# Synchronisation of the Vector engine's router-logit read with the Scalar engine's value activation in the attention stage

A Trainium2 kernel in raw Bass, reviewed for correctness before it was run.

## The reference

~~~python
import numpy as np
import jax
import jax.numpy as jnp
def _softmax(x, axis=-1):
    return jax.nn.softmax(x, axis=axis)
def _gelu(x):
    return jax.nn.gelu(x, approximate=True)
def _silu(x):
    return jax.nn.silu(x)
def _sigmoid(x):
    return jax.nn.sigmoid(x)
def _layernorm(x, axis=-1, eps=1e-05):
    m = jnp.mean(x, axis=axis, keepdims=True)
    v = jnp.var(x, axis=axis, keepdims=True)
    return (x - m) / jnp.sqrt(v + eps)
def _scatter_add(tgt, idx, src, axis=0):
    return tgt.at[idx].add(src)
def _segment_sum(src, seg, n):
    return jax.ops.segment_sum(src, seg, n)
kernel_name = 'mk_conv_attn_hybrid_d2_conv_nhwc768_r4_7c8586'
def setup_inputs(seed: int=0):
    np.random.seed(seed)
    _w = jnp.asarray
    def _rec_inputs():
        import jax
        import jax.numpy as jnp
        _gk = jax.random.key(seed)
        x = -4.65e-05 + 0.9999 * jax.random.normal(jax.random.fold_in(_gk, 1), (16, 16, 16, 192), jnp.float32)
        return x
    x = _rec_inputs()
    def _L0_conv_setup():
        import jax, jax.numpy as jnp
        import numpy as np
        P = 3
        def dct_basis(n, dtype):
            k = jnp.arange(n, dtype=dtype)[:, None]
            i = jnp.arange(n, dtype=dtype)[None, :]
            C = jnp.cos(jnp.pi / n * (i + 0.5) * k)
            scale = jnp.where(k == 0, 1.0 / np.sqrt(n), np.sqrt(2.0 / n)).astype(dtype)
            return C * scale
        key = jax.random.key(seed)
        kf, kw = jax.random.split(key)
        B, H, W, D = (16, 16, 16, 192)
        f = jax.random.normal(kf, (B, H, W, D), dtype=jnp.float32)
        W1 = jax.random.normal(kw, (D, D), dtype=jnp.float32) * 0.02
        b1 = jnp.zeros((D,), dtype=jnp.float32)
        return {'f': f, 'W1': W1, 'b1': b1}
    _L0_conv_all = _L0_conv_setup()
    _L0_conv_in = {k: v for k, v in _L0_conv_all.items() if k in ('W1', 'b1')}
    del _L0_conv_all
    def _L1_attn_setup():
        import jax, jax.numpy as jnp
        import numpy as np
        EPS = 1e-05
        def _layernorm(x, w, b):
            mu = jnp.mean(x, axis=-1, keepdims=True)
            var = jnp.mean(jnp.square(x - mu), axis=-1, keepdims=True)
            return (x - mu) * jax.lax.rsqrt(var + EPS) * w + b
        key = jax.random.key(seed)
        ks = jax.random.split(key, 8)
        B, S, D = (4, 512, 192)
        H = int(2.0 * D)
        QK = 32
        s = lambda fan_in: 1.0 / np.sqrt(fan_in)
        return {'x': jax.random.normal(ks[0], (B, S, D), dtype=jnp.float32), 'ln_w': jnp.ones((D,), jnp.float32), 'ln_b': jnp.zeros((D,), jnp.float32), 'W_hidden': jax.random.normal(ks[1], (H * 2, D), jnp.float32) * s(D), 'b_hidden': jnp.zeros((H * 2,), jnp.float32), 'W_qk': jax.random.normal(ks[2], (QK, D), jnp.float32) * s(D), 'b_qk': jnp.zeros((QK,), jnp.float32), 'gamma': jax.random.normal(ks[3], (2, QK), jnp.float32) * 0.02, 'beta': jnp.zeros((2, QK), jnp.float32), 'W_out': jax.random.normal(ks[4], (D, H), jnp.float32) * s(H), 'b_out': jnp.zeros((D,), jnp.float32)}
    _L1_attn_all = _L1_attn_setup()
    _L1_attn_in = {k: v for k, v in _L1_attn_all.items() if k in ('ln_w', 'ln_b', 'W_hidden', 'b_hidden', 'W_qk', 'b_qk', 'gamma', 'beta', 'W_out', 'b_out')}
    del _L1_attn_all
    def _L1_ffn_setup():
        import jax, jax.numpy as jnp
        import numpy as np
        B, S, H, F, E, TOP_K = (4, 512, 192, 768, 8, 2)
        key = jax.random.key(seed)
        ks = jax.random.split(key, 6)
        x = jax.random.normal(ks[0], (B, S, H), dtype=jnp.float32)
        Wr = jax.random.normal(ks[1], (E, H), dtype=jnp.float32) * 0.02
        Wi = jax.random.normal(ks[2], (E, F, H), dtype=jnp.float32) * 0.02
        bi = jnp.zeros((E, F), dtype=jnp.float32)
        Wo = jax.random.normal(ks[3], (E, H, F), dtype=jnp.float32) * 0.02
        bo = jnp.zeros((E, H), dtype=jnp.float32)
        return {'x': x, 'Wr': Wr, 'Wi': Wi, 'bi': bi, 'Wo': Wo, 'bo': bo}
    _L1_ffn_all = _L1_ffn_setup()
    _L1_ffn_in = {k: v for k, v in _L1_ffn_all.items() if k in ('Wr', 'Wi', 'bi', 'Wo', 'bo')}
    del _L1_ffn_all
    return {'x': x, 'L0_conv_W1': _L0_conv_in['W1'], 'L0_conv_b1': _L0_conv_in['b1'], 'L1_attn_ln_w': _L1_attn_in['ln_w'], 'L1_attn_ln_b': _L1_attn_in['ln_b'], 'L1_attn_W_hidden': _L1_attn_in['W_hidden'], 'L1_attn_b_hidden': _L1_attn_in['b_hidden'], 'L1_attn_W_qk': _L1_attn_in['W_qk'], 'L1_attn_b_qk': _L1_attn_in['b_qk'], 'L1_attn_gamma': _L1_attn_in['gamma'], 'L1_attn_beta': _L1_attn_in['beta'], 'L1_attn_W_out': _L1_attn_in['W_out'], 'L1_attn_b_out': _L1_attn_in['b_out'], 'L1_ffn_Wr': _L1_ffn_in['Wr'], 'L1_ffn_Wi': _L1_ffn_in['Wi'], 'L1_ffn_bi': _L1_ffn_in['bi'], 'L1_ffn_Wo': _L1_ffn_in['Wo'], 'L1_ffn_bo': _L1_ffn_in['bo']}
def reference(x, L0_conv_W1, L0_conv_b1, L1_attn_ln_w, L1_attn_ln_b, L1_attn_W_hidden, L1_attn_b_hidden, L1_attn_W_qk, L1_attn_b_qk, L1_attn_gamma, L1_attn_beta, L1_attn_W_out, L1_attn_b_out, L1_ffn_Wr, L1_ffn_Wi, L1_ffn_bi, L1_ffn_Wo, L1_ffn_bo):
    import jax
    import jax.numpy as jnp
    def _L0_conv_ref(f, W1, b1):
        import jax, jax.numpy as jnp
        import numpy as np
        P = 3
        def dct_basis(n, dtype):
            k = jnp.arange(n, dtype=dtype)[:, None]
            i = jnp.arange(n, dtype=dtype)[None, :]
            C = jnp.cos(jnp.pi / n * (i + 0.5) * k)
            scale = jnp.where(k == 0, 1.0 / np.sqrt(n), np.sqrt(2.0 / n)).astype(dtype)
            return C * scale
        B, H, W, D = f.shape
        Hp = (H + P - 1) // P * P
        Wp = (W + P - 1) // P * P
        if Hp != H or Wp != W:
            f = jnp.pad(f, ((0, 0), (0, Hp - H), (0, Wp - W), (0, 0)), mode='edge')
        C = dct_basis(P, f.dtype)
        x = f.reshape(B, Hp // P, P, Wp // P, P, D).transpose(0, 1, 3, 2, 4, 5)
        x = jnp.einsum('ap,bhwpqd->bhwaqd', C, x)
        x = jnp.einsum('bhwaqd,cq->bhwacd', x, C)
        x = jax.nn.gelu(jnp.einsum('...i,oi->...o', x, W1) + b1, approximate=False)
        x = jnp.einsum('pa,bhwpqd->bhwaqd', C, x)
        x = jnp.einsum('bhwaqd,qc->bhwacd', x, C)
        out = x.transpose(0, 1, 3, 2, 4, 5).reshape(B, Hp, Wp, D)
        return out[:, :H, :W, :]
    def _L1_attn_ref(x, ln_w, ln_b, W_hidden, b_hidden, W_qk, b_qk, gamma, beta, W_out, b_out):
        import jax, jax.numpy as jnp
        import numpy as np
        EPS = 1e-05
        def _layernorm(x, w, b):
            mu = jnp.mean(x, axis=-1, keepdims=True)
            var = jnp.mean(jnp.square(x - mu), axis=-1, keepdims=True)
            return (x - mu) * jax.lax.rsqrt(var + EPS) * w + b
        seq_len = x.shape[-2]
        normed = _layernorm(x, ln_w, ln_b)
        hg = jax.nn.silu(jnp.einsum('bsd,hd->bsh', normed, W_hidden) + b_hidden)
        v, gate = jnp.split(hg, 2, axis=-1)
        Z = jax.nn.silu(jnp.einsum('bsd,qd->bsq', normed, W_qk) + b_qk)
        q = Z * gamma[0] + beta[0]
        k = Z * gamma[1] + beta[1]
        sim = jnp.einsum('bid,bjd->bij', q, k) / seq_len
        A = jnp.square(jax.nn.relu(sim))
        V = jnp.einsum('bij,bjd->bid', A, v) * gate
        out = jnp.einsum('bih,dh->bid', V, W_out) + b_out
        return out + x
    def _L1_ffn_ref(x, Wr, Wi, bi, Wo, bo):
        import jax, jax.numpy as jnp
        import numpy as np
        B, S, H, F, E, TOP_K = (4, 512, 192, 768, 8, 2)
        xf = x.reshape(-1, x.shape[-1])
        router_logits = jnp.einsum('th,eh->te', xf, Wr)
        topk_vals, topk_idx = jax.lax.top_k(router_logits, TOP_K)
        routing_weights = jax.nn.softmax(topk_vals, axis=-1)
        h = jnp.einsum('th,efh->etf', xf, Wi) + bi[:, None, :]
        h = jax.nn.gelu(h, approximate=False)
        expert_out = jnp.einsum('etf,ehf->eth', h, Wo) + bo[:, None, :]
        expert_out = jnp.transpose(expert_out, (1, 0, 2))
        gathered = jnp.take_along_axis(expert_out, topk_idx[:, :, None], axis=1)
        out = jnp.einsum('tk,tkh->th', routing_weights, gathered)
        return out.reshape(x.shape)
    def _gn(v, G=32, eps=1e-05):
        B_, H_, W_, C_ = v.shape
        g = v.reshape(B_, H_, W_, G, C_ // G)
        m = jnp.mean(g, axis=(1, 2, 4), keepdims=True)
        s = jnp.var(g, axis=(1, 2, 4), keepdims=True)
        return ((g - m) / jnp.sqrt(s + eps)).reshape(v.shape)
    def _ln_c(v, eps=1e-06):
        m = jnp.mean(v, axis=-1, keepdims=True)
        s = jnp.var(v, axis=-1, keepdims=True)
        return (v - m) / jnp.sqrt(s + eps)
    def _ln_t(v, eps=1e-05):
        m = jnp.mean(v, axis=-1, keepdims=True)
        s = jnp.var(v, axis=-1, keepdims=True)
        return (v - m) / jnp.sqrt(s + eps)
    def _to_tokens(v):
        B_, H_, W_, C_ = v.shape
        return v.reshape(B_, H_ * W_, C_)
    def _from_tokens(t, like):
        return t.reshape(like.shape)
    x = x + _L0_conv_ref(_gn(x), L0_conv_W1, L0_conv_b1)
    t = _to_tokens(x)
    t = t + _L1_attn_ref(_ln_t(t), L1_attn_ln_w, L1_attn_ln_b, L1_attn_W_hidden, L1_attn_b_hidden, L1_attn_W_qk, L1_attn_b_qk, L1_attn_gamma, L1_attn_beta, L1_attn_W_out, L1_attn_b_out)
    t = t + _L1_ffn_ref(_ln_t(t), L1_ffn_Wr, L1_ffn_Wi, L1_ffn_bi, L1_ffn_Wo, L1_ffn_bo)
    x = _from_tokens(t, x)
    return x
_drawn_inputs = setup_inputs
def setup_inputs(seed=0):
    import zlib
    import numpy as np
    out = dict(_drawn_inputs(seed))
    spreads = {'L0_conv_b1': (0.0, 0.1),
     'L1_attn_ln_w': (1.0, 0.6),
     'L1_attn_ln_b': (0.0, 0.8),
     'L1_attn_b_hidden': (0.0, 0.8),
     'L1_attn_b_qk': (0.0, 0.8),
     'L1_attn_beta': (0.0, 0.8),
     'L1_attn_b_out': (0.0, 2.0),
     'L1_ffn_bi': (0.0, 2.0),
     'L1_ffn_bo': (0.0, 2.0)}
    factors = {'L1_attn_W_hidden': 8.0,
     'L1_attn_W_qk': 8.0,
     'L1_attn_gamma': 8.0,
     'L1_attn_W_out': 8.0,
     'L1_ffn_Wr': 28.674,
     'L1_ffn_Wi': 37.293,
     'L1_ffn_Wo': 24.685}
    for name, (base, spread) in spreads.items():
        noise = np.random.default_rng([zlib.crc32(name.encode()), seed]).standard_normal(out[name].shape)
        drawn = base * np.exp(spread * noise) if base else spread * noise
        out[name] = jnp.asarray(drawn.astype(out[name].dtype))
    for name, factor in factors.items():
        out[name] = (out[name] * factor).astype(out[name].dtype)
    return out
~~~

## The kernel before

This version failed with a data race:

~~~text
PsumBankConflict: PSUM bank conflict (core 0): Activation READ(ps) and the earlier DVE READ(ps) both use PSUM bank 2, partitions 0-31, and nothing orders them: the earlier instruction is DVE instruction #389 and engine Activation is only synchronized with DVE instructions through #380. Two engines may not access one 2048-byte PSUM bank within the same 32-partition quadrant at the same time, reads included and whether or not their bytes overlap (here partitions 0-127 on DVE and 0-127 on Activation): the bank is one single-ported RAM per partition and the hardware does not arbitrate. On trn2 the NEFF runs to completion and NRT reports TRAINIUM_NC_ERROR_TYPE_PSUM_COLLISION (NRT_EXEC_COMPLETED_WITH_ERR, code 1004), a colliding read can return corrupted data and a colliding Activation or DVE write is mostly dropped; measured for every pairing of a PE write, an Activation read or write and a DVE read or write in one block, clean across quadrants and across banks. Order the two with a semaphore wait, or put them on different banks. (neuron-cc's scheduler fences such pairs, in a pass concourse does not run; Tile serializes the accesses to each PSUM bank.)
[cut]
~~~

Parts that the change does not touch are left out, as marked.

~~~python
from contextlib import ExitStack
import numpy as np
import concourse.bass as bass
from concourse import mybir
IMAGES, SIDE, D = 16, 16, 192
TOKENS = IMAGES * SIDE * SIDE
SEQ = SIDE * SIDE
P = 128
HALVES = SEQ // P
GROUPS = 32
GC = D // GROUPS
BLOCK = 3
BROWS = -(-SIDE // BLOCK)
FCH = 2 * BROWS * BLOCK * BLOCK
NFC = BROWS // 2
KC = 96
NKC = D // KC
HID = 2 * D
QK = 32
EXPERTS, FF = 8, 768
FCHUNKS = FF // P
KA = P
KB = D - P
BIAS_HI, BIAS_LO = KB, 96
KBB = BIAS_LO + 1
VR = HID + EXPERTS
SLICE = VR + HID
OUT_W = D + EXPERTS
assert 2 * KB == P and BIAS_LO > BIAS_HI
REGION = TOKENS + P
SPARE = EXPERTS * REGION
ID, WEIGHT, DATA = 0, 1, 2
ROW = DATA + D
WIDE = D + KB
ROWS_P = TOKENS // P
TWO = 2 * P
HALF_TILES = (2 * TOKENS + EXPERTS * (P - 1)) // P
PAIRS = (HALF_TILES - EXPERTS) // 2
SINGLES = HALF_TILES - 2 * PAIRS
MOE_TILES = PAIRS + SINGLES
assert TWO == SEQ and PAIRS % 2 == 1 and SINGLES >= EXPERTS
MAX_PAIRS = TOKENS // TWO
FIRST_TILES = 3
assert FIRST_TILES % 2 == 1 and FIRST_TILES < PAIRS
assert 2 * (TOKENS - 2 * SEQ) - EXPERTS * (TWO - 1) > FIRST_TILES * TWO
LN_EPS = 1e-5
SCALED = IMAGES - 4
X_GROUPS = (1, 1, 2, 4, 8)
assert sum(X_GROUPS) == IMAGES
_WIDTHS = [("ident", P), ("ones", P), ("before", P), ("fwd0", 2 * FCH), ("fwd1", 2 * FCH),
# ... lines 51 to 54 left out
CONST_AT, CONST_W = {}, 0
# ... lines 56 to 140 left out
def build(nc, x, consts, w1, b1, ln_w, ln_b, w_hid, w_qk, b_hid, b_qk, b_i, gamma, beta, w_out, w_out_t, b_out, b_col, w_r,
          w_i, w_o, b_o, out):
    f32, f32r, i32, bf16 = mybir.dt.float32, mybir.dt.float32r, mybir.dt.int32, mybir.dt.bfloat16
    ALU, ACT, AX = mybir.AluOpType, mybir.ActivationFunctionType, mybir.AxisListType
    ds = bass.ds
    lists = nc.dram_tensor("lists", (SPARE + TWO, ROW), f32, kind="Internal").ap()
    ctx = ExitStack()
    with ctx:
        def sb(name, shape, dt=f32):
            return ctx.enter_context(nc.sbuf_tensor(name, shape, dt))
        def sem(name):
            return ctx.enter_context(nc.semaphore(name))
# ... lines 153 to 157 left out
        X = sb("X", [P, IMAGES * HALVES, D])
# ... lines 159 to 259 left out
        LATE = 3
# ... lines 261 to 285 left out
        ps = ctx.enter_context(nc.psum_tensor("ps", [P, 8, 512], f32))
# ... lines 287 to 327 left out
        normed_done, nT_ps, nT_done, z_ps, z_done, qk_done = (
            sem(n) for n in ("normed_done", "nT_ps", "nT_done", "z_ps", "z_done", "qk_done"))
        v_ps, v_done, sim_ps, sim_done, attn_done, gate_ps, gate_done = (
            sem(n) for n in ("v_ps", "v_done", "sim_ps", "sim_done", "attn_done", "gate_ps", "gate_done"))
        av_ps, gated_done, out_ps, base_done, t2_done = (
            sem(n) for n in ("av_ps", "gated_done", "out_ps", "base_done", "t2_done"))
# ... lines 334 to 353 left out
        CONV = dict(first=-4, last=IMAGES, ahead=4, behind=1, unroll=2, parity=True)
        ATTN = dict(first=-1, last=IMAGES, ahead=2, behind=1, unroll=2)
        MOE = dict(first=-1, last=MOE_TILES, ahead=1, behind=1, unroll=2, parity=True, upto=PAIRS)
# ... lines 357 to 548 left out
        def _(act):
# ... lines 550 to 601 left out
            def attn_step(i):
# ... lines 603 to 610 left out
                if not absent(i):
                    act.wait_ge(v_ps, i + 1)
                    act.activation(v_sb[:, :, :], ps_v, ACT.Silu).then_inc(v_done, 1)
                if not absent(i):
                    act.wait_ge(sim_ps, i + 1)
# ... lines 616 to 672 left out
        def _(dve):
            chain = Chain(dve, dve_self)
            INV_GROUP = 1.0 / (SEQ * GC)
# ... lines 676 to 726 left out
                    dve.wait_ge(gsum_done, i + 4)
                    wait(dve, xc_done, i + 3)
                    dve.tensor_scalar(gmean[:, :], ps_gsum, INV_GROUP, None, ALU.mult).then_inc(gmean_done, 1)
                if isinstance(i, int) and i == IMAGES:
                    low_parts(0)
                if not absent(i - 1):
                    dve.wait_ge(conv_ps, i)
                    dve.tensor_tensor(X[:, tiles(i - 1), :], X[:, tiles(i - 1), :], ps_conv,
                                      ALU.add).then_inc(conv_read, 1)
                if not absent(i + 2):
                    dve.wait_ge(gsq_done, i + 3)
                    dve.tensor_scalar(gneg[:, :], ps_gsq, -0.5 * INV_GROUP, -0.5 * LN_EPS, ALU.mult, ALU.add)
                    chain.link(dve.tensor_scalar(gvar[:, :], ps_gsq, INV_GROUP, LN_EPS, ALU.mult, ALU.add))
                    wait(dve, xn_done, i + 2)
                    chain.mark(dve.tensor_scalar(grs[:, :].bitcast(i32), gvar[:, :].bitcast(i32), -0.5,
                                                 float(0x5F3759DF), ALU.mult, ALU.add))
                if not absent(i - 1):
                    wait_alone(dve, conv_read, i, ld_const)
                    dve.bn_stats(stats[:, 0, :], X[:, ds((i - 1) * HALVES, 1), :])
                if not absent(i + 2):
                    chain.wait()
                    chain.mark(dve.tensor_tensor(newton[:, :], gneg[:, :], grs[:, :], ALU.mult))
                if not absent(i - 1):
                    dve.bn_stats(stats[:, 1, :], X[:, ds((i - 1) * HALVES + 1, 1), :])
                if not absent(i + 2):
                    chain.wait()
                    chain.mark(dve.tensor_tensor(newton[:, :], newton[:, :], grs[:, :], ALU.mult))
                if not absent(i + 4):
                    first = 0
                    for group, images in zip(ld_x, X_GROUPS):
                        if not isinstance(i, int) or first <= i + 4 < first + images:
                            dve.wait_ge(group, 16)
                        first += images
                    wait(dve, gsum_done, i + 4)
                    dve.tensor_reduce(gsum[:, :], grouped(X[:, tiles(i + 4), :]).rearrange("p t g c -> p g t c"),
                                      AX.XY, ALU.add).then_inc(gsum_in, 1)
                if not absent(i + 2):
                    chain.wait()
                    chain.mark(dve.scalar_tensor_tensor(grs[:, :], newton[:, :], 1.5, grs[:, :], ALU.add, ALU.mult))
                if not absent(i - 1):
                    dve.drain()
                    for t in range(HALVES):
                        last = dve.bn_aggr(mom[:, t, :], stats[:, t, :])
                    chain.mark(last)
                if not absent(i + 2):
                    chain.wait()
                    chain.mark(dve.tensor_tensor(newton[:, :], gneg[:, :], grs[:, :], ALU.mult))
                if not absent(i - 1):
                    chain.wait()
                    chain.mark(dve.tensor_copy(moments[:, tiles(i - 1), :], mom[:, :, :]))
                if not absent(i + 2):
                    chain.wait()
                    chain.link(dve.tensor_tensor(newton[:, :], newton[:, :], grs[:, :], ALU.mult))
                    chain.mark(dve.scalar_tensor_tensor(grs[:, :], newton[:, :], 1.5, grs[:, :], ALU.add, ALU.mult))
                if not absent(i + 3):
                    dve.wait_ge(sq_done, i + 4)
                    wait(dve, gsq_done, i + 3)
                    dve.tensor_reduce(gsq[:, :], grouped(xsq[:, :, :]).rearrange("p t g c -> p g t c"),
                                      AX.XY, ALU.add).then_inc(gsq_in, 1)
                if not absent(i + 2):
                    chain.wait()
                    chain.link(dve.tensor_tensor(newton[:, :], gneg[:, :], grs[:, :], ALU.mult))
                    chain.link(dve.tensor_tensor(newton[:, :], newton[:, :], grs[:, :], ALU.mult))
                    dve.scalar_tensor_tensor(grs[:, :], newton[:, :], 1.5, grs[:, :], ALU.add,
                                             ALU.mult).then_inc(grs_done, 1)
                elif not absent(i - 1):
                    chain.wait()
            def first_scales(lo, hi):
                mean, var, rs = moments[:, lo:hi, 0], moments[:, lo:hi, 1], rs1[:, lo:hi]
                v, neg, work = ln_var[:, lo:hi], ln_neg[:, lo:hi], ln_work[:, lo:hi]
                dve.tensor_scalar(neg, var, -0.5, -0.5 * LN_EPS, ALU.mult, ALU.add)
                chain.link(dve.tensor_scalar(v, var, LN_EPS, None, ALU.add))
                chain.link(rsqrt(rs, v, neg, work))
                chain.mark(dve.tensor_scalar(r_scale[:, lo:hi], rs, 1.0, None, ALU.add))
                chain.link(dve.tensor_tensor(a_scale[:, lo:hi], v, rs, ALU.mult))
                chain.link(dve.tensor_tensor(a_scale[:, lo:hi], a_scale[:, lo:hi], r_scale[:, lo:hi], ALU.mult))
                dve.scalar_tensor_tensor(r_bias[:, lo:hi], mean, -1.0, rs, ALU.mult, ALU.mult)
            def second_scales(lo, hi):
                mean, var, rs = moments[:, lo:hi, 0], moments[:, lo:hi, 1], rs1[:, lo:hi]
                v, neg, work = ln_var[:, lo:hi], ln_neg[:, lo:hi], ln_work[:, lo:hi]
                ns, nb = n_scale[:, lo:hi], n_bias[:, lo:hi]
                chain.link(dve.tensor_tensor(work, var, rs, ALU.mult))
                chain.link(dve.tensor_tensor(work, work, rs, ALU.mult))
                dve.tensor_scalar(neg, work, -0.5, -0.5 * LN_EPS, ALU.mult, ALU.add)
                chain.link(dve.tensor_scalar(v, work, LN_EPS, None, ALU.add))
                chain.link(dve.tensor_tensor(a_scale[:, lo:hi], a_scale[:, lo:hi], v, ALU.mult))
                chain.link(rsqrt(ns, v, neg, work))
                chain.link(dve.tensor_tensor(a_scale[:, lo:hi], a_scale[:, lo:hi], ns, ALU.mult))
                chain.link(dve.tensor_tensor(ns, ns, rs, ALU.mult))
                dve.scalar_tensor_tensor(nb, mean, -1.0, ns, ALU.mult, ALU.mult).then_inc(scales_done, 1)
            def conv_or_scales(i, odd):
                conv_step(i, odd)
                if isinstance(i, int) and i == 0:
                    weight_low_parts()
                if isinstance(i, int) and i == 1:
                    bias_low_parts()
                if isinstance(i, int) and i == SCALED:
                    first_scales(0, SCALED * HALVES)
                if isinstance(i, int) and i == SCALED + 1:
                    second_scales(0, SCALED * HALVES)
                if isinstance(i, int) and i == SCALED + 2:
                    gate_bias_low()
            pipeline(dve, conv_or_scales, **CONV, chain=chain, per=12)
            def query_key(i):
                dve.wait_ge(z_done, i + 1)
                for n, dst in enumerate((qT, kT)):
                    last = dve.tensor_scalar(dst[:, :], zT[:, :], gb_sb[:, n:n + 1], gb_sb[:, 2 + n:3 + n],
                                             ALU.mult, ALU.add)
                last.then_inc(qk_done, 1)
            def choose(r):
                shape = (P, HALVES, EXPERTS, EXPERTS)
                other = logits[:, :, :].unsqueeze(2).broadcast_to(shape)
                own = logits[:, :, :].unsqueeze(3).broadcast_to(shape)
                dve.tensor_tensor(above[:, :, :, :], other, own, ALU.is_gt)
                chain.link(dve.tensor_tensor(equal[:, :, :, :], other, own, ALU.is_equal))
                lower = K("lower").rearrange("p (a b) -> p a b", b=EXPERTS).unsqueeze(1).broadcast_to(shape)
                chain.link(dve.tensor_tensor(equal[:, :, :, :], equal[:, :, :, :], lower, ALU.mult))
                chain.link(dve.tensor_tensor(above[:, :, :, :], above[:, :, :, :], equal[:, :, :, :], ALU.add))
                chain.link(dve.tensor_reduce(rank[:, :, :], above[:, :, :, :], AX.X, ALU.add))
                for c in range(2):
                    last = dve.tensor_scalar(chosen[:, c, :], rank[:, :, :].rearrange("p t e -> p (t e)"),
                                             float(c), None, ALU.is_equal)
                chain.link(last)
                by_expert = chosen[:, :, :].rearrange("p c (t e) -> p e c t", e=EXPERTS)
                with nc.allow_low_precision(reason="whole numbers up to 2"):
                    dve.tensor_reduce(in_row[:, :], by_expert, AX.XY, ALU.add).then_inc(in_row_done, 1)
                dve.tensor_tensor(in_first[:, :], chosen[:, 0, 0:EXPERTS], chosen[:, 1, 0:EXPERTS], ALU.add)
                both = logits[:, :, :].rearrange("p t e -> p (t e)").unsqueeze(1).broadcast_to(
                    (P, 2, HALVES * EXPERTS))
                chain.link(dve.tensor_tensor(picked[:, :, :], chosen[:, :, :], both, ALU.mult))
                chain.link(dve.tensor_reduce(top[:, :, :], picked[:, :, :].rearrange(
                    "p c (t e) -> p c t e", e=EXPERTS), AX.X, ALU.add))
                chain.mark(dve.tensor_tensor(diff[:, :], top[:, 0, :], top[:, 1, :], ALU.subtract))
            def count(r):
                dve.wait_ge(prefix_ps, r + 1)
                chain.link(dve.tensor_tensor(slot[:, 0, :], list_at[:, :], ps_rows_before, ALU.add))
                dve.tensor_tensor(slot[:, 1, :], slot[:, 0, :], in_first[:, :], ALU.add)
                dve.tensor_tensor(list_at[:, :], list_at[:, :], ps_rows_all, ALU.add).then_inc(prefix_read, 1)
            def place(r):
                wait_alone(dve, prefix_read, r + 1, ld_const)
                wait(dve, scattered, r * (16 * 2 * HALVES))
                both = slot[:, :, :].rearrange("p t e -> p (t e)").unsqueeze(1).broadcast_to(
                    (P, 2, HALVES * EXPERTS))
                chain.link(dve.tensor_tensor(picked[:, :, :], chosen[:, :, :], both, ALU.mult))
                with nc.allow_low_precision(reason="whole numbers below 2**24"):
                    dve.tensor_reduce(slots[:, :, :], picked[:, :, :].rearrange("p c (t e) -> p c t e", e=EXPERTS),
                                      AX.X, ALU.add).then_inc(slots_done, 1)
                dve.wait_ge(tanh_done, r + 1)
                for rows, sign in ((row_a, 0.5), (row_b, -0.5)):
                    last = dve.tensor_scalar(rows[:, :, WEIGHT:WEIGHT + 1], tanh_d[:, :].unsqueeze(2), sign, 0.5,
                                             ALU.mult, ALU.add)
                last.then_inc(weights_done, 1)
            def make_table(ends, firsts, rows_short, before, per, out_n):
                steps, at = ("tile_rows", "tile_at") if per == P else ("pair_rows", "pair_at")
                n_regions = (P, EXPERTS, TOKENS // per)
                more = over[:, :, 0:TOKENS // per]
                chain.link(dve.tensor_tensor(n_list[:, :], ends, firsts, ALU.subtract))
                if rows_short:
                    chain.link(dve.tensor_scalar(n_list[:, :], n_list[:, :], -float(rows_short), None, ALU.add))
                chain.link(dve.tensor_tensor(more, n_list[:, :].unsqueeze(2).broadcast_to(n_regions),
                                             K(steps).unsqueeze(1).broadcast_to(n_regions), ALU.is_gt))
                chain.link(dve.tensor_reduce(n_tiles[:, :], more, AX.X, ALU.add))
                chain.link(dve.tensor_tensor_scan(t_end[:, :], K("ones")[:, 0:EXPERTS], n_tiles[:, :],
                                                  float(before), ALU.mult, ALU.add))
                dve.tensor_scalar(table_parts[:, 1, :], t_end[:, :], K("tile_no"), None, ALU.is_le)
                chain.link(dve.tensor_tensor(t_start[:, :], t_end[:, :], n_tiles[:, :], ALU.subtract))
                dve.scalar_tensor_tensor(base[:, :], t_start[:, :], -float(per), firsts, ALU.mult, ALU.add)
                chain.link(dve.tensor_scalar(started[:, :], t_start[:, :], K("tile_no"), None, ALU.is_le))
                chain.link(dve.tensor_tensor(started[:, :], started[:, :], table_parts[:, 1, :], ALU.subtract))
                chain.link(dve.scalar_tensor_tensor(table_parts[:, 0, :], base[:, :], K(at), started[:, :],
                                                    ALU.add, ALU.mult))
                dve.tensor_reduce(table[:, out_n, :], table_parts[:, :, :], AX.X, ALU.add).then_inc(table_in, 1)
            def after_pairs(dst, firsts, limit):
                dve.tensor_scalar(used[:, 0, :], t_start[:, :], float(limit), None, ALU.min)
                chain.link(dve.tensor_scalar(used[:, 1, :], t_end[:, :], float(limit), None, ALU.min))
                chain.link(dve.tensor_tensor(used[:, 0, :], used[:, 1, :], used[:, 0, :], ALU.subtract))
                chain.link(dve.scalar_tensor_tensor(dst, used[:, 0, :], float(TWO), firsts, ALU.mult, ALU.add))
            def store_table(n, lo, hi, from_lo):
                here = slice(from_lo, from_lo + hi - lo)
                dve.tensor_scalar(tile_row[:, lo:hi], ps_table[n][:, here], float(SPARE), None,
                                  ALU.add).then_inc(tiles_done, 1)
                dve.tensor_scalar(tile_expert[:, lo:hi], ps_table[n][:, P + from_lo:P + from_lo + hi - lo],
                                  float(EXPERTS - 1), None, ALU.min).then_inc(tiles_done, 1)
                dve.wait_ge(tiles_done, 2 * n + 2)
            def first_table():
                make_table(list_earlier[:, :], K("list_base"), TWO - 1, 0, TWO, 0)
                after_pairs(list_first[:, :], K("list_base"), FIRST_TILES)
            def finish_tokens(r):
                dve.wait_ge(out_ps, r + 1)
                dve.wait_ge(base_done, r + 1)
                dve.tensor_tensor(X[:, tiles(r), :], X[:, tiles(r), :], ps_out[:, :, 0:D], ALU.add).then_inc(t2_done, 1)
                wait_alone(dve, t2_done, r + 1, ld_const)
                token_moments(r)
                wait(dve, u_pow_done, r)
                dve.tensor_scalar(u_neg[:, :], mom[:, :, 1], -0.5, -0.5 * LN_EPS, ALU.mult, ALU.add)
                dve.tensor_scalar(u_var[:, :], mom[:, :, 1], LN_EPS, None, ALU.add).then_inc(u_var_done, 1)
                dve.tensor_tensor(mean_left[:, :], moments[:, tiles(r), 0], mom[:, :, 0], ALU.subtract)
                dve.tensor_tensor(both_parts[:, :, :], ps_out[:, :, D:OUT_W], from_base[:, :, :],
                                  ALU.add).then_inc(out_read, 1)
            def logits_of_base(i):
                dve.wait_ge(v_ps, i + 1)
                for t in range(HALVES):
                    a = a_scale[:, ds(i * HALVES + t, 1)]
                    last = dve.scalar_tensor_tensor(from_base[:, t, :], ps_vr[:, t, HID:VR], a, r_bias_out,
                                                    ALU.mult, ALU.add)
                last.then_inc(l1_done, 1)
            def logits_of_tokens(r):
                wait_alone(dve, out_read, r + 1, ld_const)
                for t in range(HALVES):
                    last = dve.scalar_tensor_tensor(logits[:, t, :], r_sum, mean_left[:, t:t + 1], both_parts[:, t, :],
                                                    ALU.mult, ALU.add)
                chain.link(last)
            def scale_tokens(r):
                wait_alone(dve, u_pow_done, r + 1, ld_const)
                work = newton[:, 0:HALVES]
                chain.link(dve.tensor_tensor(work, u_neg[:, :], u_pow[:, :], ALU.mult))
                chain.link(dve.tensor_tensor(work, work, u_pow[:, :], ALU.mult))
                wait(dve, row_a_done, r)
                chain.link(dve.scalar_tensor_tensor(u_scale[:, :], work, 1.5, u_pow[:, :], ALU.add, ALU.mult))
                dve.scalar_tensor_tensor(u_bias[:, :], mom[:, :, 0], -1.0, u_scale[:, :],
                                         ALU.mult, ALU.mult).then_inc(u_done, 1)
                wait(dve, tanh_done, r)
                dve.tensor_tensor(diff[:, :], diff[:, :], u_scale[:, :], ALU.mult).then_inc(diff_done, 1)
            def attn_step(i):
                r = i - 1
                if not absent(r):
                    finish_tokens(r)
                if isinstance(i, int) and i == IMAGES:
                    dve.wait_ge(table_ps, 1)
                    store_table(0, 0, FIRST_TILES, 0)
                if not absent(i):
                    logits_of_base(i)
                if not absent(r):
                    logits_of_tokens(r)
                    choose(r)
                    scale_tokens(r)
                if isinstance(i, int) and i == 0:
                    first_scales(SCALED * HALVES, IMAGES * HALVES)
                    second_scales(SCALED * HALVES, IMAGES * HALVES)
                if not absent(i + 1) and not under_conv(i + 1):
                    low_parts(i + 1)
                if not absent(i):
                    dve.wait_ge(gate_done, i + 1)
                    for k, (lo, hi) in enumerate(((0, 2), (2, 3))):
                        dve.wait_ge(av_ps, 2 * i + 1 + k)
                        dve.tensor_tensor(gatedT[:, lo:hi, :], ps_av[:, lo:hi, :], gateT[:, lo:hi, :],
                                          ALU.mult).then_inc(gated_done, 1)
                if isinstance(i, int) and i == IMAGES - 1:
                    chain.link(dve.tensor_copy(list_earlier[:, :], list_at[:, :]))
                if not absent(r):
                    count(r)
                    place(r)
                if not absent(i + 1):
                    query_key(i + 1)
                if isinstance(i, int) and i == IMAGES - 1:
                    first_table()
            dve.wait_ge(ld_attn, 16 * 5)
            dve.wait_ge(pads_ready, 1)
            dve.wait_ge(ld_rest, 16)
            pipeline(dve, attn_step, **ATTN, chain=chain, per=15)
            dve.tensor_copy(list_end[:, :], list_at[:, :]).then_inc(ends_done, 1)
            def moe_step(j, odd):
                if not absent(j + 1, MOE_TILES):
                    n = rows_of(j + 1)
                    dve.wait_ge(rows_in[1 - odd], (j + odd) * 8 + 16)
                    dve.tensor_copy(slot_rows[:, 1 - odd, 0:n, ROW:], slot_rows[:, 1 - odd, 0:n, DATA + KA:ROW]
                                    ).then_inc(twin_done, 1)
                    e = dve.value_load(tile_expert[0:1, ds(j + 1, 1)], min_val=0, max_val=EXPERTS - 1)
                    for k in range(2):
                        here = slice(k * FF, (k + 1) * FF)
                        wait_alone(dve, we_hi_done, 2 * j + 3 + k, ld_const)
                        last = dve.tensor_tensor(we_lo[:, 1 - odd, here].unsqueeze(1), we_all[:, ds(e, 1), here],
                                                 we_hi[:, 1 - odd, here].bitcast(f32).unsqueeze(1), ALU.subtract)
                    last.then_inc(we_done, 1)
                if not absent(j + 1, MOE_TILES):
                    n = rows_of(j + 1)
                    wait_alone(dve, sT_hi_done, j + 2, ld_const)
                    dve.tensor_tensor(sA_lo[:, 0:n * P], ps_sT[:, 0, 0:n * P], sA_hi[:, 0:n * P].bitcast(f32),
                                      ALU.subtract)
                    dve.tensor_tensor(sB[KB:P, 0:n * P], ps_sT[KB:P, 1, 0:n * P], sB[KB:P, 0:n * P].bitcast(f32),
                                      ALU.subtract).then_inc(sT_done, 1)
                    dve.tensor_copy(meta[:, ds(j + 1, 1), 0:n, :],
                                    slot_rows[:, 1 - odd, 0:n, ID:WEIGHT + 1].bitcast(i32).unsqueeze(1)).then_inc(meta_done, 1)
                if isinstance(j, int) and j == -1:
                    make_table(list_at[:, :], list_first[:, :], P, FIRST_TILES, TWO, 1)
                    after_pairs(single_first[:, :], list_first[:, :], PAIRS)
                    make_table(list_at[:, :], single_first[:, :], 0, 0, P, 2)
                if not absent(j - 1, MOE_TILES):
                    p = j - 1
                    n = rows_of(p)
                    e = dve.value_load(tile_expert[0:1, ds(p, 1)], min_val=0, max_val=EXPERTS - 1)
                    dve.wait_ge(y_ps, p + 1)
                    wait(dve, added, added_before(p - 1))
                    here = y_sb[:, 1 - odd, 0:n, :]
                    dve.tensor_tensor(here, ps_y[:, 0:n, :], b_o_sb[:, ds(e, 1), :].broadcast_to((P, n, D)),
                                      ALU.add).then_inc(y_read, 1)
                    dve.tensor_copy(y_row[:, 1 - odd, 0:n].unsqueeze(1), meta[:, ds(p, 1), 0:n, 0])
                    dve.wait_ge(y_read, p + 1)
                    for t in range(n):
                        w = meta[:, ds(p, 1), t, 1:2].bitcast(f32)
                        last = dve.tensor_scalar(y_sb[:, 1 - odd, t, :], y_sb[:, 1 - odd, t, :],
                                                 w.rearrange("p a b -> p (a b)"), None, ALU.mult)
                    last.then_inc(y_done[1 - odd], 1)
                if isinstance(j, int) and j == 0:
                    dve.wait_ge(table_ps, 2)
                    store_table(1, FIRST_TILES, PAIRS, FIRST_TILES)
                    store_table(2, PAIRS, MOE_TILES, 0)
            pipeline(dve, moe_step, **MOE, skip=2)
        @block.tensor
        def _(pe):
            pe.wait_ge(ld_const, 16)
            pe.wait_ge(ones_set, 4)
            def mm(dst, lhsT, rhs, start=True, stop=True):
                return pe.matmul(dst, lhsT, rhs, start=start, stop=stop)
            def turn_rows(dst, rows, here):
                pe.transpose(dst[:, 0, here], rows[:, 0:KA], K("ident"))
                return pe.transpose(dst[:, 1, here], rows[:, KA:WIDE], K("ident"))
            def turn_table(n):
                pe.wait_ge(table_in, n[-1] + 1)
                for m in n:
                    for c in range(2):
                        last = mm(ps_table[m][:, c * P:(c + 1) * P], table[:, m, c:c + 1], K("ident"))
                last.then_inc(table_ps, 1)
            def transpose_normed(i):
                pe.wait_ge(normed_done, i + 1)
                for t in range(HALVES):
                    here = slice(t * P, (t + 1) * P)
                    last = turn_rows(ps_nT, normed[:, t, :], here)
                last.then_inc(nT_ps, 1)
            def folded_bias(dst, source, bias):
                mm(dst, ln_b_wide[:, 0, :], source[:, 0, :], True, False)
                mm(dst, ln_b_wide[0:KB, 1, :], source[0:KB, 1, :], False, False)
                return mm(dst, K("bias_rows", 1), bias, False, True)
            def prepare_gate():
                pe.wait_ge(prep_done, 1)
                folded_bias(ps_b_hid, hid_in[:, :, VR:SLICE], b_hid_sb[:, VR:SLICE]).then_inc(prep_ps, 1)
            def prepare():
                pe.wait_ge(wide_done, 1)
                pe.wait_ge(ld_hid, 16 * 4)
                pe.wait_ge(ld_prep, 16 * 6)
                folded_bias(ps_b_hid, hid_in[:, :, 0:HID], b_hid_sb[:, 0:HID])
                folded_bias(ps_b_qk, w_qk_sb, b_qk_sb)
                for k in range(NKC):
                    mm(ps_sums[:, 0, :], K("ones", KC), w_r_sb[:, k, :], k == 0, k == NKC - 1)
                for k in range(NKC):
                    mm(ps_sums[:, 1, :], b_wide[:, k, :], w_r_sb[:, k, :], k == 0, k == NKC - 1)
                for c in range(HID // P):
                    for k in range(NKC):
                        last = mm(ps_out_r[:, c, :], w_out_t_sb[:, k, c * P:(c + 1) * P], w_r_sb[:, k, :],
                                  k == 0, k == NKC - 1)
                last.then_inc(prep_ps, 1)
            def conv_step(i, odd):
                if not absent(i):
                    if isinstance(i, int) and i == 0:
                        pe.wait_ge(ld_w1, 32)
                    pe.wait_ge(coef_done, i + 1)
                    for f in range(NFC):
                        for k in range(NKC):
                            rows = KC + (k == NKC - 1)
                            last = mm(ps_mix[:, f, :], coef[0:rows, k, f * FCH:(f + 1) * FCH],
                                      w1_sb[0:rows, k, :], k == 0, k == NKC - 1)
                    last.then_inc(mix_ps, 1)
                if not absent(i + 1):
                    if isinstance(i, int) and i == -1:
                        pe.wait_ge(ld_rest, 16)
                    pe.wait_ge(xn_done, i + 2)
                    for k in range(NKC):
                        ch = slice(k * KC, (k + 1) * KC)
                        mm(ps_coef[:, k, 0:2 * FCH], xn[:, 0, ch], K("fwd0"), True, False)
                        mm(ps_coef[:, k, FCH:2 * FCH], xn[:, 1, ch], K("fwd1")[:, 0:FCH], False, True)
                        last = mm(ps_coef[:, k, 2 * FCH:3 * FCH], xn[:, 1, ch], K("fwd1")[:, FCH:2 * FCH])
                    last.then_inc(coef_ps, 1)
                if not absent(i + 4):
                    pe.wait_ge(gsum_in, i + 5)
                    wait(pe, gmean_done, i + 4)
                    mm(ps_gsum, K("ones"), gsum[:, :]).then_inc(gsum_done, 1)
                if isinstance(i, int) and i == IMAGES - 1:
                    transpose_normed(0)
                if isinstance(i, int) and i == 0:
                    prepare()
                if isinstance(i, int) and i == SCALED:
                    prepare_gate()
                if not absent(i):
                    pe.wait_ge(mix_done, i + 1)
                    wait(pe, conv_read, i)
                    mm(ps_conv[:, 0, :], K("inv0a", FCH), mixed[:, 0, :], True, False)
                    mm(ps_conv[:, 0, :], K("inv0b", FCH), mixed[:, 1, :], False, True)
                    mm(ps_conv[:, 1, :], K("inv1b", FCH), mixed[:, 1, :], True, False)
                    mm(ps_conv[:, 1, :], K("inv1c", FCH), mixed[:, 2, :], False, True).then_inc(conv_ps, 1)
                if not absent(i + 3):
                    pe.wait_ge(gsq_in, i + 4)
                    wait(pe, grs_done, i + 3)
                    mm(ps_gsq, K("ones"), gsq[:, :]).then_inc(gsq_done, 1)
            pipeline(pe, conv_step, **CONV)
            pe.wait_ge(ld_attn, 16 * 5)
            pe.wait_ge(bf_set, 1)
            pe.wait_ge(prep_done, 2)
            def products(dst, hi, lo, columns, n_first, at=slice(0, SEQ)):
                wA, wB, wA_lo, wB_lo = hi[:, 0, columns], hi[:, 1, columns], lo[:, 0, columns], lo[0:KBB, 1, columns]
                pairs = ((wA, nA_hi[:, at]), (wA, nA_lo[:, at]), (wB, nB[:, at]), (wB_lo, nB_bias[:, at]),
                         (wA_lo, nA_hi[:, at]))
# ... lines 1128 to 1141 left out
            def attn_step(i):
                r = i - 1
                if not absent(i):
                    for t in range(HALVES):
                        last = products(ps_vr[:, t, :], w_hi, w_lo, slice(0, VR), True, slice(t * P, (t + 1) * P))
                    last.then_inc(v_ps, 1)
                if not absent(i):
                    pe.wait_ge(qk_done, i + 1)
# ... lines 1150 to 1158 left out
                if not absent(i):
                    pe.wait_ge(v_done, i + 1)
                    pe.wait_ge(l1_done, i + 1)
                    pe.wait_ge(attn_done, i + 1)
# ... lines 1163 to 1227 left out
def kernel(x, L0_conv_W1, L0_conv_b1, L1_attn_ln_w, L1_attn_ln_b, L1_attn_W_hidden, L1_attn_b_hidden,
# ... lines 1229 to 1237 left out
    def columns(v):
        v = np.asarray(v)
        return np.ascontiguousarray(np.stack([v[0:KA], np.tile(v[KA:D], 2)], axis=1))
# ... lines 1241 to 1267 left out
    aps = [nc.dram_tensor(f"in_{n}", a.shape, mybir.dt.from_np(a.dtype), kind="ExternalInput").ap()
           for n, a in arrays.items()]
    out = nc.dram_tensor("out_rows", (TOKENS + P, D), mybir.dt.float32, kind="ExternalOutput").ap()
# ... lines 1271 to 1276 left out
~~~

## The change

In the attention stage one PSUM product holds both the value columns and eight router-logit columns for each half image. The Scalar engine applies Silu to the value columns, and the Vector engine scales the logit columns into `from_base`. This version makes the Vector engine wait for the Scalar engine's `v_done` instead of the Tensor engine's `v_ps`, so the two readers take the shared banks one after the other.

~~~diff
--- before.py
+++ after.py
@@ -923,9 +923,9 @@
                 dve.tensor_tensor(mean_left[:, :], moments[:, tiles(r), 0], mom[:, :, 0], ALU.subtract)
                 dve.tensor_tensor(both_parts[:, :, :], ps_out[:, :, D:OUT_W], from_base[:, :, :],
                                   ALU.add).then_inc(out_read, 1)
             def logits_of_base(i):
-                dve.wait_ge(v_ps, i + 1)
+                dve.wait_ge(v_done, i + 1)
                 for t in range(HALVES):
                     a = a_scale[:, ds(i * HALVES + t, 1)]
                     last = dve.scalar_tensor_tensor(from_base[:, t, :], ps_vr[:, t, HID:VR], a, r_bias_out,
                                                     ALU.mult, ALU.add)
~~~

## The check

The check is the build for the chip, then a run in the instruction-level simulator with its race detector on. The run must end, and the outputs must be finite and agree with the reference within bounds. The ways it can end:

A. it passes
B. a data race: two accesses to the same memory (SBUF, PSUM or DRAM) that nothing orders, a PSUM bank conflict among them
C. a semaphore race: a wait that different increments can meet, or an increment or clear that is not ordered with a wait and can change what the wait sees
D. deadlock or hang: instructions wait on each other for ever, whether the build finds the cycle, the simulator stops, or the run times out
E. NaN or inf turns up in an output or on the way
F. wrong values: finite, but they differ from the reference by more than the check allows
G. a read of memory that was never written or still holds another tile's data, or an access out of bounds
H. the build refuses the kernel: no space, an operand or instruction that the hardware rules do not allow, or a check of the builder such as low-precision accumulation
I. the chip stops the program with an error

## The review, before the run

**Which pair collided.** `ps_vr[:, t, :]` holds VR = 384 + 8 = 392 fp32 columns, so each half fits in one 512-column bank. ACT reads columns 0:384 through `ps_v`, and DVE reads 384:392 of the same banks. Before the change both waited only on `v_ps`, and disjoint columns do not help, since two engines may not share a bank and quadrant (the Trainium skill, "PSUM — Partial Sum Buffer").

The reported numbers fit. Suppose #380 ends `low_parts(0)`. Then come the X add, two `bn_stats`, two `bn_aggr` and the copy (386), and two `query_key(0)` instructions (388). #389 is then `logits_of_base(0)` with t = 0. This count assumes that waits and drains are not numbered.

**New order, ACT to DVE.** `act.activation(v_sb..., ps_v, ACT.Silu).then_inc(v_done, 1)` signals on completion. `dve.wait_ge(v_done, i + 1)` therefore starts the DVE reads after the whole ACT read of both banks. Safe.

**PE write to DVE read.** The direct wait on `v_ps` is gone, but ACT waited `v_ps >= i + 1` before the Silu. The order holds transitively, and the message's "synchronized through #380" suggests the detector follows such chains. Safe.

**Reuse of the banks.** PE waits `v_done`, `l1_done` and `attn_done`, all at i + 1, before the AV products. `l1_done` is raised by the last DVE read, so the next `products(ps_vr...)` follows both readers. The next ACT Silu follows that product's `v_ps`, so it is also ordered after the previous DVE read.

**Counts.** `v_done` rises by one per image, under the same `absent(i)` guard as the DVE wait. PE already waits on it at i + 1. Values run 1 to 16, with no second producer in the shown code, so the threshold is right in peeled and looped trips.

**`from_base`.** `finish_tokens(r)` reads it before `logits_of_base(i)` rewrites it, both on DVE in program order. The change does not move either instruction.

**Deadlock, the new risk.** DVE trip i now blocks on ACT's Silu for i. That hangs only if ACT, before that Silu, waits for something DVE does later in trip i.
- - Later DVE signals in trip i include `l1_done`, `in_row_done`, `u_done`, `diff_done`, `low_parts(i + 1)`, `gated_done`, `prefix_read`, `slots_done`, `weights_done` and `qk_done` for i + 1.
- PE issues the value products first in its `attn_step(i)`. They need image i's low parts, which DVE made in trip i − 1 or under the convolution. No cycle there.
- PE's `qk_done >= i + 1` wait comes after `v_ps`, and that value comes from `query_key(i)` in the previous trip. No cycle there.
- On ACT, eight hidden lines of `attn_step` precede the Silu. If they held the tanh of r, which needs `diff_done`, or the z activation for i + 1, which needs its low parts, the cycle would close. Either would delay the Silu behind most of DVE's trip even before this change, so a later position is more natural. Earlier signals such as `u_var_done` or `t2_done` would be harmless, because `finish_tokens(r)` precedes the wait.

**Other bank sharing.** The earlier run stopped at the first attention trip, so later ACT/DVE pairs were never examined. The visible MoE code has the right pattern: DVE reads `ps_sT` only after `sT_hi_done`. `ps_out`, `ps_av` and `ps_y` show only DVE readers. The hidden bank map leaves some doubt.

**Numerics.** `a_scale` is sqrt(var + eps)·(1 + rs)·sqrt(var2 + eps), so a·(normed·Wr) equals (x − m)(1 + rs)·Wr. The `r_sum * mean_left` term supplies (m − mean2)·ΣWr. The algebra matches the residual plus the layer norm. Near-tied top-2 routing is the residual risk, and the change does not affect it.

**Initialisation and build.** Nothing new is allocated, and no operand, shape or dtype changes.

**Least trusted place:** the ACT instructions ahead of the value Silu in `attn_step`, against DVE's new wait.

Chances: A 0.68, B 0.12, C 0.01, D 0.10, E 0.01, F 0.05, G 0.01, H 0.01, I 0.01.

Forecast: A

## The result

The version failed with a data race.

~~~text
RaceCondition: Single-core race (core 0)
WRITE(from_base) without proper synchronization with prior op READ(from_base) which is DVE instruction #439, but this WRITE is only synchronized with DVE instructions through #435.
Prior Instruction I-3310 : DVE TensorTensor out=[dt.float32@both_parts_set:[[16, 128], [1, 16]]] in=[dt.float32@ps_set+3264:[[4096, 128], [200, 2], [1, 8]], dt.float32@from_base_set:[[16, 128], [1, 16]]] op=AluOpType.add  update:S[out_read]++1
Current Instruction I-3312 : DVE TensorScalarPtr wait:S[v_done]>=2 out=[dt.float32@from_base_set:[[16, 128], [1, 8]]] in=[dt.float32@ps_set+1408:[[4096, 128], [1, 8]], dt.float32@a_scale_set+2:[[32, 128], [1, 1]], dt.float32@sums_set+8:[[16, 128], [1, 8]]] op0=AluOpType.mult reverse0=False op1=AluOpType.add reverse1=False apply_transpose=False is_tensor_scalar_addr=False is_scalar_tensor_tensor=True is_tensor_tensor_scan=False negate_second_output=False 
~~~

## The repair

A later version passed the same check. Against the failing version:

~~~diff
--- before.py
+++ after.py
@@ -919,18 +919,19 @@
                 token_moments(r)
                 wait(dve, u_pow_done, r)
                 dve.tensor_scalar(u_neg[:, :], mom[:, :, 1], -0.5, -0.5 * LN_EPS, ALU.mult, ALU.add)
                 dve.tensor_scalar(u_var[:, :], mom[:, :, 1], LN_EPS, None, ALU.add).then_inc(u_var_done, 1)
                 dve.tensor_tensor(mean_left[:, :], moments[:, tiles(r), 0], mom[:, :, 0], ALU.subtract)
                 dve.tensor_tensor(both_parts[:, :, :], ps_out[:, :, D:OUT_W], from_base[:, :, :],
                                   ALU.add).then_inc(out_read, 1)
             def logits_of_base(i):
                 dve.wait_ge(v_done, i + 1)
+                wait(dve, out_read, i)
                 for t in range(HALVES):
                     a = a_scale[:, ds(i * HALVES + t, 1)]
                     last = dve.scalar_tensor_tensor(from_base[:, t, :], ps_vr[:, t, HID:VR], a, r_bias_out,
                                                     ALU.mult, ALU.add)
                 last.then_inc(l1_done, 1)
             def logits_of_tokens(r):
                 wait_alone(dve, out_read, r + 1, ld_const)
                 for t in range(HALVES):
                     last = dve.scalar_tensor_tensor(logits[:, t, :], r_sum, mean_left[:, t:t + 1], both_parts[:, t, :],
~~~

## Why

**Which accesses.** The message's operands name both lines. The writer waits for `S[v_done]>=2`, which is `dve.wait_ge(v_done, i + 1)` with i = 1. Its scale is `a_scale_set+2`, and `i * HALVES + t` = 1·2 + 0 = 2, so t = 0. Its PSUM input is `ps_set+1408` = 2·512 + 384, which is bank 2 at column HID. The instruction is therefore the first `scalar_tensor_tensor` of `logits_of_base(1)`, which writes `from_base[:, 0, :]`.

The reader updates `out_read` to 1, and its PSUM input starts at `ps_set+3264` = 6·512 + 192 with a step of 200 = OUT_W. It is the last line of `finish_tokens(0)`, which adds `ps_out[:, :, D:OUT_W]` and `from_base[:, :, :]` into `both_parts`.

**Why nothing orders them.** `from_base` has one copy. In trip i, `attn_step` first calls `finish_tokens(r)` with r = i − 1, which reads the values of the previous image. It then calls `logits_of_base(i)`, which overwrites them. Both are DVE instructions, and DVE's issue order does not count as completion: the check takes a later DVE instruction as ordered after what a wait, or another fence such as a drain, has covered.

Counting back from #439, the additions and scalings in `finish_tokens` are `both_parts` (439), `mean_left` (438), `u_var` (437) and `u_neg` (436). That makes #435 the last instruction of `token_moments`, whose body is left out. The count assumes that waits carry no number. Between `token_moments(r)` and the write stand two waits: `wait(dve, u_pow_done, r)`, which for r = 0 asks for a count of 0, and the one on `v_done`. The second `v_done` is ACT's Silu for image 1, and the tool finds that its history does not reach back to #439.

A wait on #439's own signal does exist, `wait_alone(dve, out_read, r + 1, ld_const)`. It stands in `logits_of_tokens(r)`, which is called after `logits_of_base(i)`, so it comes too late.

**The change did not create this.** ACT waits `v_ps >= i + 1` just before the Silu that raises `v_done`, so the new wait implies everything the old one did. The missing order must already have been in the version before. That run stopped on the bank 2 conflict with #389 and did not get far enough to report it.

**The repair.** One line is added: `wait(dve, out_read, i)`. `out_read` rises once per `finish_tokens(r)`, on exactly the instruction that reads `from_base`, so after `finish_tokens(i - 1)` it ends at i. For i = 1 the wait is for 1, the increment made by #439. Both writes, t = 0 and t = 1, stand behind it.

This is a real order on the reader's completion. It cannot hang, because the awaited increment belongs to an earlier instruction of the same engine. At i = 0 the count asked for is 0 and no earlier read exists. `dve.wait_ge(v_done, i + 1)` stays as it was. It deals with the ACT and DVE reads of the `ps_vr` banks and does not order this pair.

The evidence does not show the bodies of `wait` and `token_moments`. The version with the added line passed, so no further race remained for this check.

## On a chip

Nothing shown settles it. The Trainium skill page "VectorE: DVE Perf Modes" measures stale data when a DVE instruction reads what the previous one wrote, but it reports no case of a later DVE write overtaking an earlier read. If that happened here, image i's logits would replace image i − 1's before they were added, and routing could go wrong with no error.

## The review in hindsight

The review looked straight at the pair and dismissed it: "`finish_tokens(r)` reads it before `logits_of_base(i)` rewrites it, both on DVE in program order. The change does not move either instruction." It assumed that program order on one engine is enough, and that an unchanged line was already proven.

The code argues against the first assumption in several places. DVE waits on its own signals in `dve.wait_ge(y_read, p + 1)` and `wait_alone(dve, t2_done, r + 1, ld_const)`, and it uses `chain.link` and `dve.drain()`. The instruction that reads `from_base` even carries `.then_inc(out_read, 1)`, and the only DVE wait on it in the visible code comes in `logits_of_tokens`, one call after the overwrite.

The second assumption fails because the earlier run stopped on the conflict with #389. The review itself placed that at `logits_of_base(0)`, a trip in which no `finish_tokens` runs, so the pair had never been tested. It said that later ACT/DVE pairs were unexamined, but it did not extend this to pairs within DVE.

The tracing of `v_done`, the bank order and the absence of a cycle held up. The place it trusted least, ACT's instructions ahead of the Silu, was not what failed.

## What to carry to other kernels

For each single-copy buffer, check a read followed by an overwrite on the same engine as strictly as a pair on two engines: find the wait or explicit drain that covers the reader's completion and make sure it stands before the write. A signal that is waited on one call too late does not protect the overwrite that came before the wait. When a run stops at its first race, whatever had not yet run is untested, so a repair of that race calls for a fresh look at the first trip in which the pipelined stages overlap.
